# A change to a kernel

A Trainium2 kernel in Tile. Each change is traced through the code before it is run; then its result is given, and at the end why.

## The inputs

From the reference program:

~~~python
kernel_name = 'mk_adj_preln_d2_adj_512_5e125e'
~~~

The reference program's inputs, by name, type and shape:

~~~text
x: float32 [128, 128, 512]
adj: float32 [128, 128, 128]
L0_gnn_W1: float32 [1024, 512]
L0_gnn_b1: float32 [1024]
L0_gnn_gamma: float32 [1024]
L0_gnn_beta: float32 [1024]
L0_gnn_W2: float32 [512, 1024]
L0_gnn_b2: float32 [512]
L1_gnn_W: float32 [512, 1024]
~~~

## The kernel

This version passes the check below.

~~~python
from contextlib import ExitStack
import concourse.bass as bass
import concourse.tile as tile
from concourse import mybir
from concourse._compat import with_exitstack
FP = mybir.dt.float32
FR = mybir.dt.float32r
AF = mybir.ActivationFunctionType
ALU = mybir.AluOpType
AX = mybir.AxisListType
PSUM = bass.MemoryType.PSUM
DRAM = bass.MemoryType.DRAM
EPS_LN = 1e-5
EPS_DEG = 1e-6
TINY = 1.1754943508222875e-38
DOWN = 1.0 - 2.0**-13
ONE_UP = 1.0 + 2.0**-12
@with_exitstack
def gnn_kernel(
    ctx: ExitStack,
    tc: tile.TileContext,
    x: bass.AP,
    adj: bass.AP,
    w1t: bass.AP,
    b1: bass.AP,
    gamma: bass.AP,
    beta: bass.AP,
    w2t: bass.AP,
    b2: bass.AP,
    wt: bass.AP,
    out: bass.AP,
):
    nc = tc.nc
    N, C, D = x.shape
    DH = w1t.shape[1]
    P = 128
    B = 32
    Q = P // B
    KD, KH = D // P, DH // P
    assert C == P and D == 512 and DH == 2 * D
    ADD, SUB, MUL, MAX, AND = ALU.add, ALU.subtract, ALU.mult, ALU.max, ALU.bitwise_and
    copy = nc.scalar.activation
    HALVES = slice(0, 512), slice(512, 1024)
    const = ctx.enter_context(tc.tile_pool(name="const", bufs=1))
    pool = ctx.enter_context(tc.tile_pool(name="pool", bufs=1))
    dram = ctx.enter_context(tc.tile_pool(name="dram", bufs=3, space=DRAM))
    psum = ctx.enter_context(tc.tile_pool(name="psum", bufs=6, space=PSUM))
    def bank(name):
        return psum.tile([P, 512], FP, tag="w", name=name)
    def small_bank(name):
        return psum.tile([P, 512], FP, tag="n", name=name, bufs=2)
    b1_bc = const.tile([P, DH], FP, name="b1_bc")
    b2_bc = const.tile([P, D], FP, name="b2_bc")
    c0 = const.tile([P, D], FP, name="c0")
    gb = const.tile([P, 2, KH], FP, name="gb")
    eps = const.tile([P, 1], FP, name="eps")
    nc.vector.memset(eps, EPS_LN)
    def parts(tag):
        return {m: const.tile([P, KH, 512], FP, name=tag + m) for m in "hld"}
    w1, w2, w3 = parts("w1"), parts("w2"), parts("w3")
    RAW = {}
    class Chunks:
        def __init__(self, w, k, n, tag):
            self.raw = pool.tile([P, n, 512], FP, tag=tag, name="raw")
            self.h, self.l, self.d = (w[m][:, k : k + n].bitcast(FR) for m in "hld")
        def high(self):
            copy(self.h, self.raw, AF.Copy, scale=DOWN)
        def low(self, eng):
            eng.tensor_tensor(self.l, self.raw, self.h, SUB)
        def scale(self, eng=nc.scalar):
            if eng is nc.scalar:
                copy(self.l, self.l, AF.Copy, scale=4096.0)
            else:
                eng.tensor_scalar(self.l, self.l, 4096.0, None, MUL)
        def rest(self, eng):
            eng.tensor_tensor(self.d, self.l, self.h, SUB)
        def split(self, eng):
            self.high()
            self.low(eng)
            self.scale(nc.vector)
            self.rest(eng)
    def load_w1(half, i, queue):
        src = w1t.rearrange("(k p) h -> p k h", p=P)
        c = RAW[1, half, i] = Chunks(w1, KD * half + 2 * i, 2, ("r", "t1", "t2", "t3")[2 * half + i])
        queue.dma_start(out=c.raw, in_=src[:, 2 * i : 2 * i + 2, HALVES[half]])
    W2_TILES = {6: (1, "h1"), 7: (1, "h2"), 0: (1, "h3"), 1: (1, "A"), 2: (2, "t1"), 4: (2, "t2")}
    def load_w2(k):
        n, tag = W2_TILES[k]
        c = RAW[2, k] = Chunks(w2, k, n, tag)
        for j in range(Q):
            nc.sync.dma_start(
                out=c.raw[B * j : B * (j + 1)],
                in_=w2t.rearrange("(j k a) o -> j a k o", j=Q, a=B)[j, :, k : k + n])
    def scale_w2(k):
        for i in range(W2_TILES[k][0]):
            t = RAW[2, k].raw[:, i, :]
            nc.vector.tensor_scalar(t, t, vector_of(1, k + i), None, MUL)
    def load_w3(c, tag):
        src = wt.rearrange("(n j k a) o -> n j a k o", n=2, j=Q, a=B)
        RAW[3, c] = r = Chunks(w3, c, 1, tag)
        for j in range(Q):
            nc.sync.dma_start(out=r.raw[B * j : B * (j + 1), 0], in_=src[1 - c // KD, j, :, c % KD])
    def load_bias(dst, src):
        nc.sync.dma_start(out=dst, in_=src.partition_broadcast(P))
    def load_affine():
        for j in range(Q):
            for i, v in enumerate((beta, gamma)):
                nc.gpsimd.dma_start(
                    out=gb[B * j : B * (j + 1), i].rearrange("a (l m) -> a l m", m=2),
                    in_=v.rearrange("(l a) (j m) -> j a l m", a=B, j=Q)[j])
    def vector_of(i, k):
        c = 2 * (k % 4) + k // 4
        return gb[:, i, c : c + 1]
    BETA = {}
    def beta_row(k):
        if not BETA:
            BETA[0] = small_bank("pc")
        n = W2_TILES[k][0]
        for i in range(n):
            nc.tensor.matmul(BETA[0], vector_of(0, k + i).to_broadcast([P, P]), RAW[2, k].raw[:, i, :],
                             start=(k + i == 6), stop=(k + i == 5))
    def beta_out():
        nc.vector.tensor_copy(c0, BETA[0])
    X, ADJ, ADJB, ANT = {}, {}, {}, {}
    def load_blocks(dst, src, queue=nc.sync):
        for j in range(Q):
            queue.dma_start(
                out=dst[B * j : B * (j + 1)].rearrange("b (i a) -> b i a", a=B),
                in_=src.rearrange("(i b) (j a) -> j b i a", b=B, a=B)[j],
            )
    def load_x(g):
        X[g] = pool.tile([P, D], FP, tag="x", name="x_t", bufs=6)
        nc.sync.dma_start(out=X[g], in_=x[g])
    def load_adj(g):
        ADJ[g] = pool.tile([P, P], FP, tag="adj", name="adj_t")
        nc.sync.dma_start(out=ADJ[g], in_=adj[g])
    def load_adjb(g, queue=nc.sync):
        ADJB[g] = pool.tile([P, P], FP, tag="adjb", name="adjb", bufs=2)
        load_blocks(ADJB[g], adj[g], queue)
    NM, SD, RS = {}, {}, {}
    def centre(key, sums, width):
        NM[key] = nm = pool.tile([P, 1], FP, tag=f"nm{key[0]}", name="nm", bufs=2)
        copy(nm, sums, AF.Copy, scale=-1.0 / width)
    def spread(key, src, junk, width):
        ss = pool.tile([P, 1], FP, tag=f"ss{key[0]}", name="ss", bufs=2)
        copy(junk, src, AF.Square, bias=NM[key], accum_out=ss)
        SD[key] = sd = pool.tile([P, 1], FP, tag=f"sd{key[0]}", name="sd", bufs=2)
        copy(sd, ss, AF.Sqrt, bias=eps, scale=1.0 / width)
    def sums(key, src, junk, width, func=AF.Identity):
        sm = pool.tile([P, 1], FP, tag=f"sm{key[0]}", name="sm", bufs=2)
        copy(junk, src, func, accum_out=sm)
        centre(key, sm, width)
    def scales(g, kind):
        key = kind, g
        RS[key] = rs = pool.tile([P, 2], FP, tag=f"rs{kind}", name="rs", bufs=2)
        nc.vector.reciprocal(rs[:, 0:1], SD.pop(key))
        nc.vector.tensor_tensor(rs[:, 1:2], NM.pop(key), rs[:, 0:1], MUL)
    def normalise(key, dst, src, func):
        rs = RS.pop(key)
        copy(dst, src, func, bias=rs[:, 1:2], scale=rs[:, 0:1])
    SB, HT, S, DN, H0, Z, PZ = ({} for _ in range(7))
    def mean_operator(g):
        a = ADJ.pop(g)
        deg = pool.tile([P, 1], FP, tag="deg", name="deg", bufs=2)
        nc.vector.tensor_reduce(deg, a, AX.X, ADD)
        nc.vector.tensor_scalar(deg, deg, EPS_DEG, None, MAX)
        nc.vector.reciprocal(deg, deg)
        nc.vector.tensor_scalar(a, a, deg, None, MUL)
        ADJ[g] = a
    def mean_out(g):
        ANT[g] = trip_out(ADJ.pop(g), "an")
    def mean_in(g):
        d = ANT[g]
        ANT[g] = pool.tile([P, P], FP, tag="anb", name="anb")
        load_blocks(ANT[g], d)
    def mean_transpose(g):
        anb = ANT[g]
        ANT[g] = pool.tile([P, P], FP, tag="ant", name="ant", bufs=4)
        nc.vector.transpose(ANT[g], anb)
    def incidence(g):
        HT[g] = at = pool.tile([P, P], FP, tag="ht", name="adjt")
        nc.vector.transpose(at, ADJB.pop(g))
        SB[g] = sb = pool.tile([P, P + 1], FP, tag="sb", name="sb")
        nc.vector.tensor_copy(sb[:, P : P + 1], at[:, 0:1])
        nc.vector.tensor_scalar(at, at, 0.0, None, ALU.not_equal)
        cnt = pool.tile([P, 1], FP, tag="cnt", name="cnt", bufs=2)
        nc.vector.tensor_reduce(cnt, at, AX.X, ADD)
        nc.vector.tensor_scalar(cnt, cnt, 1.0, None, MAX)
        nc.vector.reciprocal(cnt, cnt)
        nc.vector.tensor_scalar(sb[:, :P], at, cnt, None, MUL)
    def node_matrix(g):
        ps = small_bank("ps_s")
        nc.tensor.matmul(ps[:, : P + 1], HT.pop(g), SB.pop(g), start=True, stop=True)
        S[g] = pool.tile([P, P], FP, tag="s", name="s", bufs=4)
        copy(S[g], ps[:, :P], AF.Copy)
        inv = pool.tile([P, 1], FP, tag="inv", name="inv", bufs=2)
        w = ps[:, P : P + 1]
        nc.vector.tensor_scalar(inv, w, TINY, None, MAX)
        nc.vector.reciprocal(inv, inv)
        DN[g] = dn = pool.tile([P, 2], FP, tag="dinv", name="dinv", bufs=6)
        nc.vector.scalar_tensor_tensor(dn[:, 0:1], w, 0.0, inv, ALU.is_gt, MUL)
        nc.vector.tensor_scalar(dn[:, 1:2], dn[:, 0:1], ONE_UP, None, MUL)
    def x_sums(g):
        H0[g] = pool.tile([P, D], FP, tag="B", name="h0")
        sums((1, g), X[g], H0[g], D)
        spread((1, g), X[g], H0[g], D)
    def x_norm(g):
        normalise((1, g), H0[g], X[g], AF.Relu)
    def residual(g, eng=nc.gpsimd):
        eng.tensor_tensor(X[g], X[g], H0[g], ADD)
        eng.tensor_tensor(X[g], X[g], b2_bc, ADD)
    def conv1_nodes(g):
        PZ[g] = z = small_bank("pz")
        for k in range(KD):
            nc.tensor.matmul(z[:, k * P : (k + 1) * P], H0[g][:, k * P : (k + 1) * P], S[g],
                             start=True, stop=True)
    def conv1_high(g):
        Z[g] = z = pool.tile([P, 3, KD, P], FP, tag="z", name="z")
        h, l, d = (z[:, i].rearrange("p k c -> p (k c)").bitcast(FR) for i in range(3))
        pz = PZ.pop(g)
        copy(h, pz, AF.Copy, scale=DOWN)
        def low():
            nc.vector.tensor_tensor(l, pz, h, SUB)
        def rest():
            nc.vector.scalar_tensor_tensor(d, h, 2.0**-12, l, MUL, SUB)
        PZ[g] = low, rest
    def conv1_low(g):
        PZ[g][0]()
    def conv1_rest(g):
        PZ.pop(g)[1]()
        z = Z[g].bitcast(FR)
        Z[g] = [lambda k, i=i: z[:, i, k, :] for i in range(3)]
    def product(left, w, k0, kk, main, name, between=None):
        wr = [w[m].bitcast(FR) for m in "hld"]
        pm, pd = bank(name + "m"), bank(name + "d")
        for i in range(2):
            for k in range(kk):
                nc.tensor.matmul(pm, left[i](k), wr[i][:, k0 + k, :], start=(i == 0 and k == 0),
                                 stop=(i == 1 and k == kk - 1))
        main(pm)
        if between:
            between()
        for k in range(kk):
            nc.tensor.matmul(pd, left[2](k), wr[2][:, k0 + k, :], start=(k == 0),
                             stop=(k == kk - 1), skip_group_check=True)
        return pd
    R, PR, NT, N_LEFT, G, PG, PY, H3, H3T, H_LEFT, GB, PB, OP = ({} for _ in range(13))
    def conv1_weights(g, half):
        if half == 0:
            R[g] = pool.tile([P, DH], FP, tag="r", name="r")
        cols = HALVES[half]
        r, dn = R[g][:, cols], DN[g]
        PR[g, half] = product(Z[g], w1, KD * half, KD,
                              lambda pm: copy(r, pm, AF.Copy, scale=dn[:, 1:2]), "r")
    def conv1_out(g, half):
        cols = HALVES[half]
        r, dn = R[g][:, cols], DN[g]
        nc.vector.scalar_tensor_tensor(r, PR.pop((g, half)), dn[:, 0:1], r, MUL, ADD)
        nc.gpsimd.tensor_tensor(r, r, b1_bc[:, cols], ADD)
    def inner_sums(g):
        sums((2, g), R[g], R[g], DH, AF.Relu)
        spread((2, g), R[g], pool.tile([P, DH], mybir.dt.bfloat16, tag="hbt", name="junk"), DH)
    def inner_norm(g):
        normalise((2, g), R[g], R[g], AF.Identity)
    def trip_out(src, name):
        d = dram.tile(list(src.shape), FP, tag=name + "d", name=name + "_scratch")
        nc.sync.dma_start(out=d, in_=src)
        return d
    def trip_in(d, tag, name):
        width = d.shape[1]
        t = pool.tile([P, Q, width // P, B], FP, tag=tag, name=name + "b")
        for j in range(Q):
            nc.sync.dma_start(out=t[B * j : B * (j + 1)].rearrange("b i k a -> b i (k a)"),
                              in_=d.rearrange("(i b) (j e) -> j b i e", b=B, j=Q)[j])
        return t
    def turned(t, tag, name):
        nt = pool.tile([P, t.shape[2], P], FP, tag=tag, name=name + "t")
        nc.vector.transpose(nt.rearrange("p k (i b) -> p k i b", b=B),
                            t.rearrange("p i k a -> p k i a"))
        return nt
    def inner_out(g):
        NT[g] = trip_out(R.pop(g), "n")
    def inner_in(g):
        NT[g] = trip_in(NT[g], "t2", "n")
    SPLIT = {}
    def split_high(key, a, tags):
        h, l, d = ([list(a.shape), FP, tag, key[0] + m] for tag, m in zip(tags, "hld"))
        def part(shape, dtype, tag, name):
            return pool.tile(shape, dtype, tag=tag, name=name).bitcast(FR)
        h = part(*h)
        copy(h, a, AF.Copy, scale=DOWN)
        def low():
            SPLIT[key] = part(*l)
            nc.gpsimd.tensor_tensor(SPLIT[key], a, h, SUB)
        def rest():
            low = SPLIT.pop(key)
            t = part(*d)
            nc.vector.scalar_tensor_tensor(t, h, 2.0**-12, low, MUL, SUB)
            return [lambda k, v=v: v[:, k, :] for v in (h, low, t)]
        return low, rest
    def inner_turn(g):
        NT[g] = turned(NT[g], "t1", "n")
    def inner_high(g):
        NT[g] = split_high(("n", g), NT[g], ("t3", "t2", "t1"))
    def inner_low(g):
        NT[g][0]()
    def inner_rest(g):
        N_LEFT[g] = NT.pop(g)[1]()
    def conv2_weights(g, between):
        PG[g] = product(N_LEFT.pop(g), w2, 0, KH, lambda pm: PY.update({g: pm}), "g", between)
    def conv2_main(g):
        G[g] = t = pool.tile([P, D], FP, tag="A", name="g")
        copy(t, PY.pop(g), AF.Copy, scale=ONE_UP)
    def conv2_weights_out(g):
        nc.vector.tensor_tensor(G[g], PG.pop(g), G[g], ADD)
    def conv2_bias(g):
        nc.gpsimd.tensor_tensor(G[g], G[g], c0, ADD)
    def conv2_nodes(g):
        PY[g] = py = small_bank("py")
        nc.tensor.matmul(py, S.pop(g), G.pop(g), start=True, stop=True)
    def conv2_out(g):
        nc.vector.scalar_tensor_tensor(X[g], PY.pop(g), DN.pop(g)[:, 0:1], X[g], MUL, ADD)
    def layer1_sums(g):
        H3[g] = pool.tile([P, D], FP, tag="A", name="h3")
        sums((3, g), X[g], H3[g], D)
        spread((3, g), X[g], H3[g], D)
    def layer1_norm(g):
        normalise((3, g), H3[g], X[g], AF.Relu)
    def layer1_trip_out(g):
        H3T[g] = trip_out(H3.pop(g), "h")
    def layer1_trip_in(g):
        H3T[g] = trip_in(H3T[g], "hbt", "h")
    def layer1_turn(g):
        H3T[g] = turned(H3T[g], "h1", "h")
    def layer1_high(g):
        H3T[g] = split_high(("h", g), H3T[g], ("h2", "h3", "h1"))
    def layer1_low(g):
        H3T[g][0]()
    def layer1_rest(g):
        H_LEFT[g] = H3T.pop(g)[1]()
    def layer1_mean(g):
        GB[g] = t = pool.tile([P, D], FP, tag="B", name="gb_t")
        PB[g] = product(H_LEFT[g], w3, 0, KD,
                        lambda pm: copy(t, pm, AF.Copy, scale=ONE_UP), "b")
    def layer1_mean_out(g):
        nc.vector.tensor_tensor(GB[g], PB.pop(g), GB[g], ADD)
    def layer1_self(g):
        OP[g] = product(H_LEFT.pop(g), w3, KD, KD, lambda pm: PB.update({g: pm}), "a")
    def layer1_self_main(g):
        o = pool.tile([P, D], FP, tag="A", name="o")
        copy(o, PB.pop(g), AF.Copy, scale=ONE_UP)
        OP[g] = o, OP[g]
    def aggregate(g):
        nc.tensor.matmul(OP[g][1], ANT.pop(g), GB.pop(g), start=False, stop=True,
                         skip_group_check=True)
    def finish(g):
        o, pd = OP.pop(g)
        nc.vector.tensor_tensor(o, pd, o, ADD)
        nc.vector.scalar_tensor_tensor(X[g], o, 0.0, X[g], MAX, ADD)
        nc.sync.dma_start(out=out[g], in_=X.pop(g))
    def step(s, extra={}):
        def do(f, g, *a):
            if 0 <= g < N:
                f(g, *a)
            for x in extra.get(f.__name__ + "".join(map(str, a)), ()):
                x()
        def between():
            do(aggregate, s - 3)
        do(layer1_low, s - 3)
        do(conv2_bias, s - 2)
        do(conv1_weights, s, 0)
        do(conv1_out, s, 0)
        do(layer1_rest, s - 3)
        do(residual, s + 1)
        do(mean_operator, s)
        do(mean_out, s)
        do(conv1_weights, s, 1)
        do(conv1_out, s, 1)
        do(conv2_nodes, s - 2)
        do(conv2_out, s - 2)
        do(inner_turn, s - 1)
        do(conv1_nodes, s + 1)
        do(layer1_sums, s - 2)
        do(inner_high, s - 1)
        do(inner_low, s - 1)
        do(scales, s - 2, 3)
        do(mean_in, s)
        do(conv1_high, s + 1)
        do(layer1_mean, s - 3)
        do(layer1_norm, s - 2)
        do(layer1_trip_out, s - 2)
        do(conv1_low, s + 1)
        do(conv1_rest, s + 1)
        do(layer1_mean_out, s - 3)
        do(layer1_self, s - 3)
        do(inner_sums, s)
        do(inner_rest, s - 1)
        do(layer1_trip_in, s - 2)
        do(layer1_self_main, s - 3)
        do(scales, s, 2)
        do(incidence, s + 2)
        do(inner_norm, s)
        do(inner_out, s)
        if 0 <= s - 1 < N:
            conv2_weights(s - 1, between)
        else:
            between()
        do(finish, s - 3)
        do(load_adjb, s + 4)
        do(load_adj, s + 1)
        do(inner_in, s)
        do(load_x, s + 3)
        do(x_sums, s + 2)
        do(layer1_turn, s - 2)
        do(scales, s + 2, 1)
        do(conv2_main, s - 1)
        do(x_norm, s + 2)
        do(conv2_weights_out, s - 1)
        do(layer1_high, s - 2)
        do(mean_transpose, s)
        do(node_matrix, s + 2)
    def head():
        copy(eps_root, eps, AF.Sqrt)
        load_x(0)
        load_adjb(0, nc.scalar)
        for half in range(2):
            for i in range(2):
                load_w1(half, i, nc.sync)
        load_affine()
        load_bias(b1_bc, b1)
        load_adjb(1)
        load_x(1)
        load_bias(b2_bc, b2)
        for k in (6, 7, 0, 1):
            load_w2(k)
        load_adj(0)
        x_sums(0)
        incidence(0)
        scales(0, 1)
        RAW[1, 0, 0].high()
        x_norm(0)
        node_matrix(0)
        RAW[1, 0, 1].high()
        RAW[1, 0, 0].low(nc.vector)
        RAW[1, 0, 1].low(nc.gpsimd)
        conv1_nodes(0)
        RAW[1, 0, 0].scale()
        conv1_high(0)
        RAW[1, 0, 1].scale()
        conv1_low(0)
        conv1_rest(0)
        RAW[1, 0, 0].rest(nc.vector)
        RAW[1, 0, 1].rest(nc.gpsimd)
        RAW[1, 1, 0].high()
        RAW[1, 1, 1].high()
        RAW[1, 1, 0].low(nc.vector)
        RAW[1, 1, 1].low(nc.gpsimd)
        RAW[1, 1, 0].scale()
        conv1_weights(0, 0)
        RAW[1, 1, 1].scale()
        RAW[1, 1, 0].rest(nc.vector)
        RAW[1, 1, 1].rest(nc.gpsimd)
        residual(0, nc.vector)
        conv1_out(0, 0)
        load_x(2)
        load_w2(2)
        load_w2(4)
        incidence(1)
        x_sums(1)
        conv1_weights(0, 1)
        node_matrix(1)
        scales(1, 1)
        x_norm(1)
        conv1_out(0, 1)
        load_adjb(2)
        load_adjb(3)
        incidence(2)
        for k in (6, 7, 0, 1):
            beta_row(k)
        conv1_nodes(1)
        conv1_high(1)
        for k in (2, 4):
            beta_row(k)
        for k in (6, 7, 0, 1):
            scale_w2(k)
        inner_sums(0)
        conv1_low(1)
        conv1_rest(1)
        residual(1, nc.vector)
        scales(0, 2)
        inner_norm(0)
        inner_out(0)
        for k in (2, 4):
            scale_w2(k)
        beta_out()
        node_matrix(2)
        for k in W2_TILES:
            RAW[2, k].high()
            RAW[2, k].low(nc.vector)
            RAW[2, k].scale(nc.vector)
            if k != 4:
                RAW[2, k].rest(nc.gpsimd)
        mean_operator(0)
        inner_in(0)
        mean_out(0)
        load_x(3)
        load_adjb(4)
        conv1_weights(1, 0)
        conv1_out(1, 0)
        x_sums(2)
        conv1_weights(1, 1)
        scales(2, 1)
        x_norm(2)
        conv1_out(1, 1)
        inner_turn(0)
        inner_high(0)
        inner_low(0)
        conv1_nodes(2)
        conv1_high(2)
        RAW[2, 4].rest(nc.vector)
        inner_rest(0)
        conv2_weights(0, lambda: None)
        inner_sums(1)
        conv1_low(2)
        conv1_rest(2)
        incidence(3)
        node_matrix(3)
        scales(1, 2)
        inner_norm(1)
        inner_out(1)
        load_adj(1)
        mean_in(0)
        for c, tag in zip(range(3), ("h1", "h2", "h3")):
            load_w3(c, tag)
        residual(2)
        conv2_main(0)
        conv2_weights_out(0)
        mean_operator(1)
        mean_out(1)
        x_sums(3)
        scales(3, 1)
        x_norm(3)
        inner_in(1)
        mean_in(1)
        load_adj(2)
        load_x(4)
        load_adjb(5)
        mean_transpose(0)
        mean_transpose(1)
    eps_root = const.tile([P, 1], FP, name="eps_root")
    with tc.manual_schedule():
        def load(*cs):
            return [lambda c=c, t=t: load_w3(c, t) for c, t in zip(cs, ("h1", "h2", "h3"))]
        def split(*cs):
            return [lambda c=c: RAW[3, c].split(nc.vector) for c in cs]
        head()
        step(2, {
            "conv1_out0": split(0, 1, 2) + load(3, 4, 5),
            "inner_low": split(3, 4, 5) + load(6, 7),
            "inner_rest": split(6, 7),
        })
        for s in range(3, N + 3):
            step(s)
_OUT = ((128, 128, 512), "float32")
def kernel(x, adj, L0_gnn_W1, L0_gnn_b1, L0_gnn_gamma, L0_gnn_beta, L0_gnn_W2, L0_gnn_b2, L1_gnn_W):
    import numpy as np
    import concourse.bacc as bacc
    from concourse.bass_utils import run_bass_kernel_spmd
    given = {
        "x": np.asarray(x),
        "adj": np.asarray(adj),
        "w1t": np.asarray(L0_gnn_W1).T,
        "b1": np.asarray(L0_gnn_b1),
        "gamma": np.asarray(L0_gnn_gamma).reshape(-1, 128).T,
        "beta": np.asarray(L0_gnn_beta).reshape(-1, 128).T,
        "w2t": np.asarray(L0_gnn_W2).T,
        "b2": np.asarray(L0_gnn_b2),
        "wt": np.asarray(L1_gnn_W).T,
    }
    nc = bacc.Bacc("TRN2", target_bir_lowering=False, num_devices=1)
    arrays, args = {}, []
    for name, a in given.items():
        a = np.ascontiguousarray(a)
        arrays[f"in_{name}_dram"] = a
        args.append(nc.dram_tensor(f"in_{name}_dram", a.shape, mybir.dt.from_np(a.dtype), kind="ExternalInput").ap())
    shape, dtype = _OUT
    args.append(nc.dram_tensor("out_dram", shape, mybir.dt.from_np(np.dtype(dtype)), kind="ExternalOutput").ap())
    with tile.TileContext(nc) as tc:
        gnn_kernel(tc, *args)
    r = run_bass_kernel_spmd(nc, [arrays], core_ids=[0])
    return r.results[0]["out_dram"]
~~~

## The check

Each version is built for the chip and then run in the instruction-level simulator with its race detector on. The run must end, and the outputs must be finite and agree with the reference within bounds. A version can fail by a data race, a semaphore race, a deadlock, NaN or inf, wrong values, a read of memory that it has not written, or a refusal by the build. The simulator fills memory that was never written with NaN and refuses most reads of bytes that still belong to an earlier tile. Tile gives a tile its slot at its first write; tiles of one tag take their slots in the order in which the code first writes them, while other ready work may be reordered; a deadlock over slots is found when the kernel is built.

## Change 1, to the kernel above

~~~diff
--- before.py
+++ after.py
@@ -523,8 +523,6 @@
         inner_sums(1)
         conv1_low(2)
         conv1_rest(2)
-        incidence(3)
-        node_matrix(3)
         scales(1, 2)
         inner_norm(1)
         inner_out(1)
@@ -533,6 +531,8 @@
         for c, tag in zip(range(3), ("h1", "h2", "h3")):
             load_w3(c, tag)
         residual(2)
+        incidence(3)
+        node_matrix(3)
         conv2_main(0)
         conv2_weights_out(0)
         mean_operator(1)
@@ -546,7 +546,6 @@
         load_x(4)
         load_adjb(5)
         mean_transpose(0)
-        mean_transpose(1)
     eps_root = const.tile([P, 1], FP, name="eps_root")
     with tc.manual_schedule():
         def load(*cs):
@@ -555,9 +554,9 @@
             return [lambda c=c: RAW[3, c].split(nc.vector) for c in cs]
         head()
         step(2, {
-            "conv1_out0": split(0, 1, 2) + load(3, 4, 5),
-            "inner_low": split(3, 4, 5) + load(6, 7),
-            "inner_rest": split(6, 7),
+            "inner_low": split(0, 1, 2) + load(3, 4, 5) + [lambda: mean_transpose(1)],
+            "inner_rest": split(3, 4, 5) + load(6, 7),
+            "finish": split(6, 7),
         })
         for s in range(3, N + 3):
             step(s)
~~~

### Trace

1. The diff, in order.
 - Head, first hunk: `incidence(3)` and `node_matrix(3)` leave their place after `conv1_rest(2)` (tags adjb, ht, sb, cnt, s, inv, dinv; PSUM tag n).
 - Head, second hunk: the same pair returns after `residual(2)`, before `conv2_main(0)`.
 - Head, third hunk: `mean_transpose(1)` leaves the end (tags anb, ant).
 - Step 2 extras: `split(0,1,2)+load(3,4,5)` move from `conv1_out0` to `inner_low`, joined by `mean_transpose(1)`. `split(3,4,5)+load(6,7)` move to `inner_rest`, and `split(6,7)` to `finish` (tags h1, h2, h3; the w3 constants).

2. Is every adjb tile still available to `incidence(3)`? Tag adjb has two slots, so tiles 0..5 alternate. `load_adjb(4)` needs tile 2 released, and `incidence(2)` comes earlier. `load_adjb(5)` needs tile 3 released by `incidence(3)`. The new place precedes `load_adjb(5)` in the head, so the sync queue waits only on older vector work.

3. `incidence(3)` writes ht and sb, one slot each. Their last users were `HT.pop(2)` and `SB.pop(2)` in `node_matrix(2)`, well before. `node_matrix(3)` follows directly, so nothing else claims either slot.

4. PSUM tag n has two slots. Around the move, its tiles are ps_s(2), pz(2), ps_s(3), then py(0) in step 2. ps_s(2) has its readers in `node_matrix(2)`, and pz(2) is last read by `conv1_low(2)`. The calls crossed by the move (`scales`, `inner_norm`, DMAs, `residual(2)`) take no n bank. The order of first writes within n is unchanged.

5. Who reads S[3] and DN[3] first? `conv1_nodes(3)` in step 2 reads S[3], and `conv1_weights(3, 0)` in step 3 reads DN[3]. Both follow. S has four slots for graphs 0..3, so S[3] needs no release; dinv has six.

6. Could the later pair form a cycle with the w banks? `conv2_weights(0)` has already written PY[0] and the pd tile. `conv2_main(0)` on scalar stands behind the S[3] copy, which waits for the matmul, which waits for `incidence(3)` on vector. That vector work needs only adjb(3), loaded long before. `conv2_weights_out(0)` comes after it on vector, and no tensor instruction needed by ps_s(3) waits on that. No loop appears.

7. Tag anb has one slot. Tile 0 is written by `mean_in(0)`, and tile 1 by `mean_in(1)`, which waits for the vector read in `mean_transpose(0)`, placed later in text. Vector work before that transpose needs x(3), adj(1) and adjb(3), all loaded ahead of `mean_in(1)` on sync. The transpose stays at the head's end, so sync is released.

8. When must tile 1 leave anb? The next writer is `mean_in(2)`. In step 2 the order is `do(inner_low, 1)` with its extras, `do(scales, 0, 3)`, then `do(mean_in, 2)`. The new `mean_transpose(1)` thus precedes it. Before that point `mean_operator(2)` needs `load_adj(2)`, behind `mean_in(1)` on sync; that waits for `mean_transpose(0)`, not for `mean_transpose(1)`. The dictionary entry ANT[1] is the anb tile when transposed, and becomes ant for `aggregate(1)` in step 4. The ant order 0, 1, 2 holds.

9. Do the extras all fire? `do` looks up `f.__name__` plus arguments outside the range test. In step 2, `do(finish, -1)` skips the function yet runs `extra["finish"]`. `inner_low` and `inner_rest` have no extra arguments, so their keys match.

10. Slots h1..h3: raw 0,1,2 are written in the head and kept until `inner_low`. Then splits 0..2, loads 3,4,5; at `inner_rest` splits 3..5, loads 6 to h1 and 7 to h2; at `finish` splits 6,7. The only other users in step 2 are `layer1_turn(0)` (h1) and `layer1_high(0)` (h2, h3, h1), after `finish`. `layer1_trip_in(0)` uses hbt. Each load therefore waits on splits already issued, and each split on loads already issued.

11. Are all w3 chunks ready? The first reader is `layer1_mean(0)` in step 3, taking k = 0..3; `layer1_self(0)` takes 4..7. All eight splits are written in step 2. The const tiles are separate from the raw tiles, so delaying their writes crosses no reader.

12. The inner split of graph 1 uses t3, t2, t1. The extras after `inner_low` touch none of these, and `SPLIT` is keyed by graph. Shapes and allocations are unchanged, so no space or operand rule is newly involved.

13. Weighing: the riskiest move is `mean_transpose(1)` against the single anb slot, closed by `do(mean_in, s)` standing after `do(inner_low, s - 1)`. Next is `split(6,7)` against h1, closed by `do(layer1_turn, s - 2)` after `do(finish, s - 3)`. No fault was found; a pass is forecast.

Verdict before the run: it passes the check (chance of passing: 94 in 100).

### Result

The version passed the check.

## Why change 1 passed

A near version deadlocked:

~~~text
DeadlockException: Deadlock detected!
Tile ht_805 (needed by I-806, InstStreamTranspose from kernel.py::278) is waiting for a slot of tag 'h1' of pool 'pool' (bufs=1); all of that tag's slots are held by raw_725.
If the tiles on a line above must be live at the same time, raise bufs= for their tag or give some of them another tag.
  line 587, in kernel: with tile.TileContext(nc) as tc:
~~~

From that version to this one:

~~~diff
--- before.py
+++ after.py
@@ -557,5 +557,5 @@
             "inner_low": split(0, 1, 2) + load(3, 4, 5) + [lambda: mean_transpose(1)],
             "inner_rest": split(3, 4, 5) + load(6, 7),
-            "x_norm": split(6, 7),
+            "finish": split(6, 7),
         })
         for s in range(3, N + 3):
~~~

The closest limit is tag `h1`, which has one slot. `load_w3(6)` puts raw chunk 6 there, and the slot is free only after chunk 6's `split` has read it. The next tile of the tag is the `ht` tile that `layer1_turn(0)` writes.

In step 2 `do(finish, s - 3)` stands before `do(layer1_turn, s - 2)`. `do` runs the extras even when graph -1 is out of range, so `"finish": split(6, 7)` issues every read of raw 6 first.

The near version hung the same splits on `"x_norm"`. `do(x_norm, s + 2)` comes after `do(layer1_turn, s - 2)`. The transpose then needed the slot while the raw tile's reads stood behind it in program order: the one in `high` on scalar, and the one in `low` on vector, the transpose's own engine. The message names this: `ht_805`, needed by an `InstStreamTranspose`, waits for tag `h1`, held by `raw_725`. That `raw_725` is chunk 6 is likely from the code; the message gives no chunk.

The deciding rule, drawn from the code and the message, is that in this fixed schedule a read that frees a one-slot tile must not stand behind the tag's next first write on the same engine, nor otherwise wait on it. A later place in the text alone is not fatal: in the head `mean_in(1)` writes `anb` from sync before `mean_transpose(0)` reads the older tile on vector, and this version passes.

The other tight move is also closed: `mean_transpose(1)` runs after `inner_low`, before `do(mean_in, s)` needs the single `anb` slot.

On a chip. No chip run of this version is shown, and a pass in the simulator leaves that open.

The trace in hindsight. The forecast was right. Steps 9 and 10 decided it: the `finish` extras fire for graph -1, and they precede `layer1_turn(0)`. Step 13 ranked `anb` as riskiest and `h1` next; both were closed by the right lines.

Step 10 is false in one place: "`layer1_high(0)` (h2, h3, h1)" as users in step 2. `split_high` allocates only the high part when called, so that call writes only `h2` and reads the `h1` tile. The `h3` part is written in `layer1_low(0)` and the new `h1` part in `layer1_rest(0)`, both in step 3. The closure stands.

The pass settles the doubts over `adjb`, `anb` and the `n` banks for this build and simulator.

To carry over. When a split that frees a one-slot tag is moved to another hook of a manually ordered step, check that the hook precedes the tag's next first write, and that the hook fires when its own graph index is out of range.
